# A change to a kernel

A Trainium2 kernel in raw Bass. Each change is traced through the code before it is run; then its result is given, and at the end why.

## The inputs

The reference program's inputs, by name, type and shape:

~~~text
L0_attn_h: float32 [2, 1024, 512]
L0_attn_Wq_c: float32 [512, 128]
L0_attn_Wq_up: float32 [128, 2048]
L0_attn_Wk: float32 [512, 128]
L0_attn_Wv: float32 [512, 128]
L0_attn_W_comp: float32 [8192, 128]
L0_attn_q_norm_w: float32 [128]
L0_attn_k_norm_w: float32 [128]
L0_attn_sink: float32 [16]
L0_attn_Wg: float32 [4, 512, 512]
L0_attn_Wo: float32 [2048, 512]
L0_ffn_wq_gate: int32 [1408, 512]
L0_ffn_s_gate: float32 [1408]
L0_ffn_wq_up: int32 [1408, 512]
L0_ffn_s_up: float32 [1408]
L0_ffn_wq_down: int32 [512, 1408]
L0_ffn_s_down: float32 [512]
L0_c: float32 [2, 512]
L0_wmod: float32 [512, 3072]
~~~

## The kernel

This version passes the check below. Parts that the changes do not touch are left out, as marked.

~~~python
from collections import namedtuple
from contextlib import ExitStack
from functools import partial
import concourse.bass as bass
from concourse import mybir
F32 = mybir.dt.float32
F32R = mybir.dt.float32r
U32 = mybir.dt.uint32
I32 = mybir.dt.int32
ALU = mybir.AluOpType
ACT = mybir.ActivationFunctionType
AX = mybir.AxisListType
P = 128
BATCH, SEQ, C = 2, 1024, 512
# ... lines 15 to 18 left out
CHUNKS = TILES // CHUNK
W = CHUNK * P
H, D, M = 16, 128, 16
HALF = 32
NB = SEQ // M
HG = 4
GPT = H // HG
# ... lines 26 to 29 left out
INTER = 512
# ... lines 31 to 34 left out
PLACE = (1, 2, 0) + tuple(range(3, HB))
ZERO_POINT = 128.0
# ... lines 37 to 39 left out
CUTS = 6
# ... lines 41 to 43 left out
R = P // 2
K_LOW, K_TAKE, K_INSIDE, K_CMASK = 0, R, 2 * R, 2 * R + 2 * P
# ... lines 46 to 58 left out
def build_program(nc, x_in, W_qkv, Wq_up, W_comp, q_w, k_w, sink, W_go,
                  wq_blocks, s_blocks, s_down, cond, wmod, table, out):
    with ExitStack() as whole:
# ... lines 62 to 64 left out
        bank = [banks[:, i] for i in range(8)]
# ... lines 66 to 86 left out
        norm = {"z": sb(whole, "z2", [P, CHUNK, C])}
        for name, shape in (("stats", [P, CHUNK, 6]), ("meanvar", [P, CHUNK, 2]), ("rstd", [P, CHUNK]), ("minus_half", [P, CHUNK]), ("minus_zero", [P, 1])):
            norm[name] = sb(whole, name + "2", shape)
        for name in ("stat", "var", "rs", "z_done", "tr_mm", "exact_known", "ones_read", "tiles_out"):
            norm[name] = whole.enter_context(nc.semaphore("g_" + name))
# ... lines 92 to 98 left out
        w_in = [Counter(whole.enter_context(nc.semaphore(f"w_in{h}")), 0) for h in range(AHEAD_WEIGHTS)]
        norm["h_hi"], norm["h_lo"] = (whole.enter_context(nc.semaphore(n)) for n in ("g_h_hi", "g_h_lo"))
        hi_early = whole.enter_context(nc.semaphore("hi_early"))
        mid_out = [whole.enter_context(nc.semaphore(f"mid_out{slot}")) for slot in range(2)]
        with ExitStack() as attn:
            kons = sb(attn, "kons", [P, K_PERSIST])
            low = kons[0:R, K_LOW:K_LOW + R]
            sinkb = sb(attn, "sinkb", [P, H // 2])
            sink_e = sb(attn, "sink_e", [P, H // 2])
            with ExitStack() as first:
                own = projection_buffers(sb, first)
            fold = sb(attn, "fold", [P, H, 2, C], F32R)
            wup = sb(attn, "wup", [P, 2, H * D], F32R)
            ga = sb(attn, "ga", [P, BATCH, C])
            with ExitStack() as folding:
                go_raw = sb(folding, "go_raw", [P, 4, 2 * C])
                go = sb(folding, "go", [P, 4, 2, 2 * C], F32R)
                raw_up = sb(folding, "raw_up", [P, H * D])
            with ExitStack() as scope:
                buffers = attention_buffers(sb, scope)
                sem = semaphores(nc, scope)
                front, units = front_programs(
# ... lines 121 to 153 left out
                def _(pe):
                    front.tensor(pe)
# ... lines 156 to 162 stand in the diff
    def give_back():
        nc.clear_and_free_semaphores(made)
# ... lines 165 to 171 left out
PIECES_COMP = 4
PER_PIECE = M // PIECES_COMP
# ... lines 174 to 181 stand in the diff
    under_wup = dict(raw_qkv=([P, KC, P + KV], F32), ksq=([P, CHUNK, D], F32), kn=([P, 2, CHUNK, D], F32),
                     rope_all=([P, TPB * P], F32))
    q_half, v_half, k_half = ([P, CHUNK, 2, P], F32R), ([P, CHUNK, 2, 2, P], F32R), ([P, 2, CHUNK, P], F32R)
    under_ga = dict(q_even=q_half)
    under_go_raw = dict(x_late=([P, 2, CHUNK, C], F32))
    under_go = dict(mod_cols=([P, 2, KC, C], F32), q_odd=q_half, v_odd=v_half, k_odd=k_half)
# ... lines 188 to 201 left out
def front_programs(sem, banks, bank, own, x_tok, W_qkv, W_comp, W_go, Wq_up, q_w, k_w, sink, cond, wmod,
# ... lines 203 to 220 left out
    table_in, rope_in, mod_in, w_in, small_in, late_in = map(sem, (
# ... lines 222 to 224 left out
    ring_in = [sem(f"ring_in{r}") for r in range(4)]
# ... lines 226 to 228 left out
    sink_steps, stats_done, var_done, rstd_done, z_done, hT_mm, h_done = map(sem, (
        "sink_steps", "stats_done", "var_done", "rstd_done", "z_done", "hT_mm", "h_done"))
    qc_mm, kv_mm, v_copied, k_sq, k_sum, k_rs, k_scaled, k_rope1, k_rope, kT_mm = map(sem, (
        "qc_mm", "kv_mm", "v_copied", "k_sq", "k_sum", "k_rs", "k_scaled", "k_rope1", "k_rope", "kT_mm"))
    q_hi, q_lo, k_hi, k_lo, v_hi, v_lo, v_diff, v_dhi, v_dlo, zero_stored = map(sem, (
        "q_hi", "q_lo", "k_hi", "k_lo", "v_hi", "v_lo", "v_diff", "v_dhi", "v_dlo", "zero_stored"))
    q_stored, v_stored, k_stored = ([sem(f"{name}_stored{slot}") for slot in range(2)] for name in "qvk")
    gate_out, unit_mm, sd_done = map(sem, ("gate_out", "unit_mm", "sd_done"))
    comp_mm, ck_act, ck_pe, ck_dve, ck_pool = map(sem, ("comp_mm", "ck_act", "ck_pe", "ck_dve", "ck_pool"))
    go_hi, go_lo, f_mm, f_hi, f_lo, cols_mm, gate_mm, gate_step, row_step, rows_done, cols_done = map(sem, (
        "go_hi", "go_lo", "f_mm", "f_hi", "f_lo", "cols_mm", "gate_mm", "gate_step", "row_step",
        "rows_done", "cols_done"))
    up_hi, up_lo, kqw_done, ckq_hi, ckq_lo = map(sem, ("up_hi", "up_lo", "kqw_done", "ckq_hi", "ckq_lo"))
    keys4 = banks[:, 5:7].rearrange("p b (t n) -> p (b t) n", n=KV)[:, :, 0:D]
    values4 = banks[:, 5:7].rearrange("p b (t n) -> p (b t) n", n=KV)[:, :, D:KV]
    def load_go(sp, n):
        if n >= 4:
            sp.wait_ge(go_lo, n - 3)
# ... lines 247 to 252 stand in the diff
    def stored(sp):
        sp.wait_ge(zero_stored, 16 * (2 * BATCH + 2))
        for slot in range(2):
            sp.wait_ge(q_stored[slot], 16 * CHUNKS // 2)
            sp.wait_ge(v_stored[slot], 2 * 16 * CHUNKS // 2)
            sp.wait_ge(k_stored[slot], 16 * CHUNKS // 2)
    def sync(sp):
        def load_comp(piece):
            at = slice(piece * PER_PIECE, (piece + 1) * PER_PIECE)
# ... lines 262 to 292 left out
    def scalar(act):
# ... lines 294 to 332 left out
        def value_parts(c, b):
# ... lines 334 to 337 left out
            act.activation(v_out[slot][:, :, 0, 0], v32[:, c * CHUNK + b + 1:(c + 1) * CHUNK + b + 1], ACT.Copy).then_inc(v_hi, 1)
            act.wait_ge(v_diff, c + 1)
            act.activation(v_out[slot][:, :, 1, 0], v_less[:], ACT.Copy).then_inc(v_dhi, 1)
        def store_value(c):
            act.wait_ge(v_dlo, c + 1)
            act.wait_ge(v_lo, c + 1)
            for kind, first in enumerate((c * CHUNK + c // (CHUNKS // BATCH) + 1, c * CHUNK)):
                act.dma_start(v_parts[kind][first * P:(first + CHUNK) * P].rearrange("(t p) b n -> p t (b n)", p=P),
                              v_out[c % 2][:, :, kind].rearrange("p t b n -> p t (b n)").bitcast(F32)).then_inc(v_stored[c % 2], 16)
        def key(c):
            slot = c % 2
            act.wait_ge(kT_mm, c + 1)
            if c >= 2:
                act.wait_ge(k_stored[slot], 16 * (c // 2))
            act.activation(k_out[slot][:, 0], bank[7][:].rearrange("p (t n) -> p t n", t=CHUNK),
                           ACT.Copy, scale=kqw[:, 0:1]).then_inc(k_hi, 1)
        def store_key(c, b):
# ... lines 355 to 377 stand in the diff
        channels(0, 0)
        act.dma_start(rope_all[:], table[:, K_ROPE:K_ROPE + TPB * P]).then_inc(rope_in, 16)
        act.wait_ge(sink_steps, 1)
        act.activation(sink_e[:], sink_e[:], ACT.Exp).then_inc(sink_steps, 1)
# ... lines 382 to 393 left out
                key(c - 1)
# ... lines 395 to 401 stand in the diff
            act.dma_start(k_parts[:, :, first:first + P], zeros[:].bitcast(F32)).then_inc(zero_stored, 16)
            act.dma_start(v_parts[0][first:first + P], zeros[:].bitcast(F32)).then_inc(zero_stored, 16)
        def gate_row(n):
            act.wait_ge(gate_mm, n + 1)
            act.activation(gates[:, n], bank[GATE_BANK[n]][:], ACT.Copy).then_inc(gate_out, 1)
        key(CHUNKS - 1)
        store_key(CHUNKS - 1, BATCH - 1)
# ... lines 409 to 422 stand in the diff
        act.wait_ge(ck_pe, 1)
        act.activation(ck_sq[:], bank[1][:, 0:P], ACT.Square, accum_out=cs1[:, 0:1]).then_inc(ck_act, 1)
        act.wait_ge(ck_pe, 2)
        act.activation(ckT[:], bank[2][:, 0:P], ACT.Copy).then_inc(ck_act, 1)
        act.activation(ckq[:, :, 0], bank[2][:, 0:P].rearrange("p (b n) -> p b n", b=BATCH), ACT.Copy,
                       scale=qw_col[:, 0:1]).then_inc(ckq_hi, 1)
        act.wait_ge(ck_act, 3)
        for b in range(BATCH):
# ... lines 431 to 442 stand in the diff
                              ).then_inc(zero_stored, 16)
# ... lines 444 to 450 stand in the diff
        dve.memset(minus_half[:], -0.5).then_inc(zeroed, 1)
# ... lines 452 to 460 left out
        def normalise(c):
            dve.wait_ge(var_done, CHUNK * (c + 1))
            dve.wait_ge(rstd_done, 2 * (c + 1))
            for t in range(CHUNK):
                dve.tensor_scalar(xs[c][:, t], xs[c][:, t], meanvar[:, t, 0:1], rstd[:, t, 0:1],
                                  ALU.subtract, ALU.mult).then_inc(z_done, 1)
# ... lines 467 to 475 left out
        def scale_key(c):
# ... lines 477 to 480 left out
            dve.tensor_tensor(kn[:, c % 2], keys4, kr[:].unsqueeze(2).broadcast_to([P, CHUNK, D]),
                              ALU.mult).then_inc(k_scaled, 1)
        def value(c, b):
            dve.wait_ge(v_hi, c + 1)
            dve.tensor_tensor(v_out[c % 2][:, :, 0, 1], v32[:, c * CHUNK + b + 1:(c + 1) * CHUNK + b + 1],
                              v_out[c % 2][:, :, 0, 0].bitcast(F32), ALU.subtract).then_inc(v_lo, 1)
            dve.wait_ge(v_dhi, c + 1)
            dve.tensor_tensor(v_out[c % 2][:, :, 1, 1], v_less[:], v_out[c % 2][:, :, 1, 0].bitcast(F32),
                              ALU.subtract).then_inc(v_dlo, 1)
        def key(c):
            dve.wait_ge(k_hi, c + 1)
            dve.scalar_tensor_tensor(k_out[c % 2][:, 1], bank[7][:].rearrange("p (t n) -> p t n", t=CHUNK), kqw[:, 0:1],
                                     k_out[c % 2][:, 0].bitcast(F32), ALU.mult, ALU.subtract).then_inc(k_lo, 1)
        dve.wait_ge(zeroed, 3)
        statistics(0)
        normalise(0)
# ... lines 497 to 510 stand in the diff
        for c in range(CHUNKS):
# ... lines 512 to 520 left out
                value(c, c // (CHUNKS // BATCH))
# ... lines 522 to 528 stand in the diff
        gate_steps(dve, gates[:, 0], sign, mag, ga, gate_step)
# ... lines 530 to 536 stand in the diff
        for b in range(BATCH):
            last = dve.tensor_tensor(row[:, b], row[:, b], sdrow[:], ALU.mult)
        last.then_inc(sd_done, 1)
        dve.wait_ge(ck_pool, 2)
        dve.tensor_scalar(ck_nd[:], bank[1][:, 0:P], cs1[:, 1:2], None, ALU.mult).then_inc(ck_dve, 1)
        dve.wait_ge(ck_dve, 1)
        dve.tensor_tensor(ck_nd[:], ck_nd[:], kw_row[:], ALU.mult).then_inc(ck_dve, 1)
# ... lines 544 to 557 stand in the diff
            pool.wait_ge(var_done, CHUNK * (c + 1))
# ... lines 559 to 562 left out
            pool.tensor_tensor(rstd[:, :, 0], rstd[:, :, 0], minus_half[:], ALU.pow).then_inc(rstd_done, 1)
        def key_value(c, b):
            pool.wait_ge(k_sum, c + 1)
            if c:
                pool.wait_ge(k_scaled, c)
            pool.tensor_scalar(kr[:], kss[:], 1.0 / D, RMS_EPS, ALU.mult, ALU.add).then_inc(k_rs, 1)
            pool.wait_ge(k_rs, 2 * c + 1)
            pool.tensor_tensor(kr[:], kr[:], minus_half[:], ALU.pow).then_inc(k_rs, 1)
            pool.wait_ge(v_copied, c + 1)
# ... lines 572 to 597 left out
    def tensor(pe):
# ... lines 599 to 667 left out
        def comp(m):
            pe.wait_ge(comp_in[m // PER_PIECE], 16)
            for k in range(KC):
                last = pe.matmul(bank[0][:, 0:P].rearrange("p (t n) -> p t n", n=PER), comp_raw[:, m, k],
# ... lines 672 to 695 stand in the diff
                last = pe.matmul(bank[GATE_BANK[n]][:], silu_rows[:, k], mod_two[:, n, k], start=(k == 0), stop=(k == KC - 1))
            last.then_inc(gate_mm, 1)
        pe.wait_ge(rows_done, 1)
        for m in range(M):
# ... lines 700 to 703 left out
            elif m in (3, 10):
                columns(m // 8, mod_cols[:, m // 8], range(KC // 2, KC)).then_inc(cols_mm, 1)
            elif m == 5:
                key(CHUNKS - 1)
            elif m == 6:
                pe.wait_ge(q_lo, CHUNKS)
# ... lines 710 to 738 stand in the diff
    def unit_low(dve, f):
        dve.wait_ge(f_hi, H - HG + f + 1)
        dve.tensor_tensor(fold[:, H - HG + f, 1], bank[UNIT_BANK[f]][:], fold[:, H - HG + f, 0].bitcast(F32), ALU.subtract
                          ).then_inc(f_lo, 1)
    spent = [Counter(done, CHUNKS) for done in (qc_mm, kv_mm, v_copied, k_sq, k_sum, k_scaled, q_hi, q_lo,
                                                k_hi, k_lo, v_hi, v_lo, v_diff, v_dhi, v_dlo)]
    spent += [Counter(arrived, 16) for arrived in (*comp_in, shift_in, scale_in)]
# ... lines 746 to 752 stand in the diff
    return out[:].rearrange("p (k b n) -> p k b n", k=KC, b=BATCH)[:, :, :, 0]
def repeat_rows(act, csil, silu_rows, done):
    for b in range(BATCH):
        last = act.activation(silu_rows[:, :, b * SHARE:(b + 1) * SHARE], csil[:, :, b:b + 1].broadcast_to([P, KC, SHARE]),
                              ACT.Copy)
# ... lines 758 to 770 left out
WG = HG * P
LOCAL = 3 * R
KEYS = LOCAL + NB
def attention_buffers(sb, scope):
    over_raw = dict(
        logits=([P, GPT, HG, NB + 1], F32), cs=([P, 2, HG, NB + 1], F32), prob=([P, GPT, HG, P + 1], F32), ws=([P, 2, HG], F32),
# ... lines 777 to 779 left out
        pp=([P, 2, 2, WG], F32R), both=([P, 2, 2, WG], F32R), aoT=([P, 2, 2, WG], F32R), y_t=([P, C], F32),
        x_t=([P, 2, C], F32), gap2=([P, C], F32))
    over_up = dict(v_st=([P, 2, 8, P], F32R))
    opening = dict(
        q_st=([P, 2, 2, P], F32R), rope_st=([P, 2, P], F32), k_st=([P, 2, 2, 2, KEYS], F32R),
# ... lines 785 to 791 left out
def attention_programs(sem, buffers, units, banks, bank, x_tok, x_mid, q_parts, k_parts, v_parts, ck_parts, ckq_parts, table, kons,
# ... lines 793 to 796 left out
     v_st, ss, rq, exponent, epsilon, qn, ropb, qT) = (buffers[n] for n in (
         "logits cs prob ws wr cmx csm crs squares_w flag ones pp both aoT y_t x_t pc q_st rope_st k_st v_st "
         "ss rq exponent epsilon qn ropb2 qT").split())
    minus_zero = norm["minus_zero"]
    sq = arena[:, CHUNK * C:CHUNK * C + HG * D].rearrange("p (h d) -> p h d", h=HG)
# ... lines 802 to 811 left out
    Q, T, O, Y = bank[4:8]
    T_COMP, T_PROBS = bank[2:4]
    S = banks[:, 0:2].rearrange("p b (u n) -> p (b u) n", n=KEYS)
# ... lines 815 to 823 left out
    NEVER = -1e30
# ... lines 825 to 845 left out
    def steps(engine, *operations, alone=(0,), late=None, after=None):
# ... lines 847 to 862 left out
        for r in range(DEPTH):
# ... lines 864 to 869 stand in the diff
        if since(count):
            engine.wait_ge(s[name], count)
    def tensor(pe):
        def three(out, pairs, start=True, stop=True):
            n = len(pairs)
            for q, (lhs, rhs) in enumerate(pairs):
                for u, (a, b) in enumerate(((0, 0), (0, 1), (1, 0))):
                    last = pe.matmul(out, lhs[a], rhs[b], start=start and q == 0 and u == 0,
                                     stop=stop and q == n - 1 and u == 2)
# ... lines 879 to 897 stand in the diff
            if opening(g, 0):
                pe.wait_ge(units.f_lo, 2 * HG + 2)
            heads = T[:].rearrange("p (a h n) -> p h a n", a=2, n=R)
# ... lines 901 to 906 stand in the diff
            wait(pe, "tanhed", g.n(1))
            wait(pe, "c_log", g.n(1))
            if opening(g, 0):
                pe.wait_ge(units.f_lo, HG + 2)
            for u in range(HG):
                keys = k_st[:, g.tile_slot, u // 2]
                query_parts = [qT[:, g.slot, part, u * P:(u + 1) * P] for part in range(2)]
                seen = slice(0, LOCAL + g.blocks)
                last = three(S[:, u, seen], [(query_parts, (keys[:, 0, seen], keys[:, 1, seen]))])
            last.then_inc(s["sc_mm"], 1)
        def transpose_probs(g):
            wait(pe, "p_nrm", g.n())
# ... lines 919 to 935 stand in the diff
            wait(pe, "ao_lo", g.n(1))
            if opening(g, 0):
                pe.wait_ge(units.f_lo, H - HG + 3)
            vs, ps = v_st[:, g.tile_slot], pp[:, g.slot]
            for half in range(2):
                cols = slice(half * WG // 2, (half + 1) * WG // 2)
# ... lines 942 to 944 left out
        def other_values(g):
# ... lines 946 to 949 left out
            for half in range(2):
                cols = slice(half * WG // 2, (half + 1) * WG // 2)
# ... lines 952 to 970 left out
        def first_transposes():
# ... lines 972 to 981 left out
            pe.matmul(Q[:, 0:1], ones[:], flag[:, 1:2], start=True, stop=True).then_inc(s["flag_mm"], 1)
        def first_products():
            pe.wait_ge(hi_early, 1)
            pe.wait_ge(norm["h_hi"], 2 * 2)
            for w in (1, 0):
                for k in range(KC):
# ... lines 988 to 990 left out
                    cols = slice(w * C + k * P, w * C + (k + 1) * P)
                    for x in range(2 if k < KC - 1 else 1):
                        pe.matmul(bank[w][:], w_hi[:, PLACE[0], cols], norm["hT"][0][:, x, k], start=(k == 0 and x == 0), stop=False)
        steps(pe, (0, query), (3, transpose_probs), (2, scores), (3, transpose_compressed), (4, project_first),
              (1, transpose_query), (3, window_values), (4, project_second), (3, other_values), alone=EVERY,
# ... lines 996 to 1007 stand in the diff
        def compressed_high(g):
            wait(act, "cT_mm", g.n())
            wait(act, "cv_mm", g.n(2))
            for pair in range(2):
                last = act.activation(by_pair(both[R:P, g.slot, HIGH])[:, :, pair],
# ... lines 1013 to 1033 stand in the diff
        def tanh(g):
            wait(act, "pT_mm", g.n(GPT))
            if g.starts_batch:
                before = kons[:, K_INSIDE + P:K_INSIDE + 2 * P].rearrange("p (u n) -> p u n", u=2)
                act.activation(prob[:, g.j, 0:2, R:P], before, ACT.Copy, scale=0.0)
            wait(act, "merged", g.n())
            for units, keys in window(g):
# ... lines 1041 to 1060 left out
        def weight_squares(g):
# ... lines 1062 to 1065 left out
            if n >= 0:
# ... lines 1067 to 1070 left out
                act.activation(piece, piece.bitcast(I32), ACT.Square, bias=minus_zero[:, 0:1],
                               accum_out=squares_w[:, bass.ds(g.m * CUTS + n, 1)]).then_inc(s["w_squared"], 1)
# ... lines 1073 to 1082 left out
        load_words(0)
        steps(act, (4, out_high), (3, probs_high), (0, squares), (3, compressed_high), (2, tanh), (2, exp), (0, weight_squares),
# ... lines 1085 to 1093 stand in the diff
            mask = kons[:, K_CMASK:K_PERSIST].rearrange("p (u n) -> p u n", u=HG)[:, :, first:first + g.blocks]
            dve.scalar_tensor_tensor(logits[:, g.j, :, 0:g.blocks], S_COMP[:, :, 0:g.blocks], LENGTH * SCALE, mask,
                                     ALU.mult, ALU.add).then_inc(s["c_log"], 1)
        def merge(g):
            take = kons[:, K_TAKE:K_TAKE + R].bitcast(U32).unsqueeze(1).broadcast_to([P, HG, R])
            dve.copy_predicated(S_OLD, take, S_NEW).then_inc(s["merged"], 1)
        def compressed_max(g):
            wait(dve, "c_log", g.n())
            wait(dve, "c_sub", g.n(2))
            if g.starts_batch:
                wait(dve, "c_wide", 1 + (g.c + 1 if g.m else 0))
# ... lines 1105 to 1111 stand in the diff
        def compressed_low(g):
            wait(dve, "cT_hi", g.n())
            for pair in range(2):
                last = dve.tensor_tensor(by_pair(both[R:P, g.slot, LOW])[:, :, pair],
                                         T_COMP[half_rows(pair), 0:2 * P].rearrange("p (a n) -> p a n", n=P),
                                         by_pair(both[R:P, g.slot, HIGH].bitcast(F32))[:, :, pair], ALU.subtract)
            last.then_inc(s["cT_lo"], 1)
        def masked_low(g):
            wait(dve, "p_lo", g.n())
            dve.tensor_tensor(both[0:R, g.slot, LOW].rearrange("p (h n) -> p h n", n=R),
                              pp[0:R, g.slot, LOW].bitcast(F32).rearrange("p (h n) -> p h n", n=R),
                              low.unsqueeze(1).broadcast_to([R, WG // R, R]), ALU.mult).then_inc(s["pm_lo"], 1)
# ... lines 1124 to 1140 stand in the diff
            wait(dve, "c_sum", g.n())
            wait(dve, "c_nrm", g.n(2))
            dve.reciprocal(crs[:, g.slot], csm[:, g.slot]).then_inc(s["c_rec"], 1)
        def window_sum(g):
            wait(dve, "exped", g.n())
            if g.starts_batch:
                inside = kons[:, K_INSIDE:K_INSIDE + R].unsqueeze(1).broadcast_to([P, HG, R])
                merged = prob[:, g.j, :, 0:R]
                dve.tensor_tensor(merged, merged, inside, ALU.mult).then_inc(s["w_masked"], 1)
                wait(dve, "w_masked", g.c + 1 + GPT * FIRST_OF_BATCH.index(g.m))
            dve.tensor_reduce(ws[:, g.slot], prob[:, g.j], AX.X, ALU.add).then_inc(s["w_sum"], 1)
# ... lines 1152 to 1155 left out
        def tile_out(g):
            if g.j == GPT - 1:
                wait(dve, "wp_mm", g.n())
                wait(dve, "x_done", g.tile() * 2)
                dve.tensor_tensor(y_t[:], Y[:], ga[:, bass.ds(g.tile() // TPB, 1), :].rearrange("p b c -> p (b c)"),
# ... lines 1161 to 1177 stand in the diff
            dve.bn_stats(norm["stats"][:, t], xs_ffn[:, 0, t]).then_inc(norm["stat"], 1)
        def first_means():
# ... lines 1180 to 1182 left out
        def first_normal(tiles):
            dve.wait_ge(norm["rs"], 2)
            for t in tiles:
                dve.tensor_scalar(norm["z"][:, t], xs_ffn[:, 0, t], norm["meanvar"][:, t, 0:1], norm["rstd"][:, t:t + 1],
                                  ALU.subtract, ALU.mult).then_inc(norm["z_done"], 1)
# ... lines 1188 to 1217 left out
    def gpsimd(pool):
# ... lines 1219 to 1236 left out
        def hide_blocks(g):
            if isinstance(g.m, int) and g.m * UNROLL + g.c in range(GROUPS // BATCH - GPT, GROUPS // BATCH):
                wait(pool, "c_sub", g.n())
                pool.memset(logits[:, g.j, :, PER:NB], NEVER).then_inc(s["c_wide"], 1)
        def over(g, lo, n):
            return rope_st[:, g.tile_slot, lo:lo + n].unsqueeze(1).broadcast_to([P, HG, n])
        def rotate(g):
            wait(pool, "q_sc", g.n())
            wait(pool, "q_rope", g.n(1))
            wait(pool, f"rope_in{g.tile_slot}", g.loaded())
            x = qn[:, g.slot]
# ... lines 1248 to 1250 left out
        def rotate_rest(g):
            x = qn[:, g.slot]
            wait(pool, "q_r1", g.n(1, 3) + 2)
# ... lines 1254 to 1259 stand in the diff
            pool.tensor_tensor(pc[:, g.slot].rearrange("p (h n) -> p h n", h=HG), cs[:, g.slot, :, 0:NB],
                               crs[:, g.slot].unsqueeze(2).broadcast_to([P, HG, NB]), ALU.mult
                               ).then_inc(s["c_nrm"], 1)
        def over_sum_last(g):
            wait(pool, "w_rec", g.n())
            h = HG - 1
            pool.tensor_tensor(prob[:, g.j, h, 0:P], prob[:, g.j, h, 0:P], wr[:, g.slot, h:h + 1].broadcast_to([P, P]), ALU.mult
# ... lines 1267 to 1269 left out
        def add_tile(g):
            if g.j == GPT - 1:
                slot = g.tile_slot
                wait(pool, "y_st", g.tiles())
                wait(pool, f"x_in{slot}", g.loaded(32))
                add_half(slot, slice(0, C // 2))
# ... lines 1276 to 1284 stand in the diff
            pool.wait_ge(norm["rs"], 1)
            pool.tensor_tensor(norm["rstd"][:], norm["rstd"][:], norm["minus_half"][:], ALU.pow).then_inc(norm["rs"], 1)
        steps(pool, (3, masked_high), (0, square_sum), (0, rsqrt), (2, compressed_less_max), (2, over_sum_last),
              (2, hide_blocks), (5, add_tile), (6, add_rest), (0, rotate), (2, compressed_over_sum), (0, rotate_rest), alone=(0, FIRST_OF_BATCH[1] - 1, FIRST_OF_BATCH[1], NORMAL_BODY), late={(NORMAL_BODY, CHUNK + 1): first_deviation})
    def sync(sp):
# ... lines 1290 to 1292 left out
        def load_keys(t, slot):
# ... lines 1294 to 1297 left out
            sp.dma_start(rope_st[:, slot], table[:, bass.ds(K_ROPE + (t % TPB) * P, P)]).then_inc(s[f"rope_in{slot}"], 16)
# ... lines 1299 to 1321 left out
        def stored(slot, nth):
# ... lines 1323 to 1378 left out
def feed_forward_programs(spent, bank, x_mid, out_tok, ident, arena, xs, x_in, wq_words, sg, row, modT, inexact,
# ... lines 1380 to 1383 left out
    z, stats, meanvar, rstd, minus_half, minus_zero = (norm[n] for n in (
# ... lines 1385 to 1391 left out
    GU, Y = bank[0:4], bank[4:8]
# ... lines 1393 to 1400 left out
        for slot in range(2):
# ... lines 1402 to 1420 left out
        for slot in range(2):
            sp.wait_ge(x_out[slot].sem, x_out[slot].start + 16 * (CHUNKS // 2 - 1 + CHUNK))
    def tensor(pe):
# ... lines 1424 to 1453 left out
        def chunks(passes):
            for c in range(CHUNKS):
                for h in range(HB):
# ... lines 1457 to 1466 left out
                    for w in (1, 0):
                        if w == 0 and ahead:
                            pe.wait_ge(h_hi, 2 * (KC * (c + 1) + h - AHEAD) + 2)
                        for k in range(KC):
                            if h == 0 and w == 1:
                                pe.wait_ge(h_lo, KC * c + k + 1)
                            for q, (a, x) in enumerate(passes):
                                if n == 0 and q < 2 and (k, q) != (KC - 1, 1):
                                    continue
                                cols = slice(w * C + k * P, w * C + (k + 1) * P)
# ... lines 1477 to 1521 left out
    def vector(dve):
        def weight_low(h):
# ... lines 1524 to 1527 left out
            at = PLACE[h]
# ... lines 1529 to 1619 left out
def _table(np):
# ... lines 1621 to 1623 left out
    at = (r % (R // M)) * M + r // (R // M)
# ... lines 1625 to 1646 left out
def _layouts(np, inputs):
# ... lines 1648 to 1659 left out
    go = np.stack([wg, wo], axis=3).reshape(P, groups * INTER // P, 2 * C)
# ... lines 1661 to 1683 left out
~~~

## The check

Each version is built for the chip and then run in the instruction-level simulator with its race detector on. The run must end, and the outputs must be finite and agree with the reference within bounds. A version can fail by a data race, a semaphore race, a deadlock, NaN or inf, wrong values, a read of memory that it has not written, or a refusal by the build. The simulator fills memory that was never written with NaN and refuses most reads of bytes that still belong to an earlier tile.

## Change 1, to the kernel above

~~~diff
--- before.py
+++ after.py
@@ -156,7 +156,7 @@
                     attention.tensor(pe)
                     feed_forward.tensor(pe)
 Programs = namedtuple("Programs", "sync scalar vector gpsimd tensor")
-Units = namedtuple("Units", "load_rest stored late_in rope_in sink_steps up_lo go_lo f_lo sd_done unit high low spent")
+Units = namedtuple("Units", "load_rest stored late_in rope_in sink_steps up_lo go_lo f_lo sd_done unit high low rest_steps rest_high rest_low spent")
 Counter = namedtuple("Counter", "sem start")
 def semaphores(nc, scope, prefix=""):
     made = []
@@ -174,8 +174,8 @@
 SHARE = P // BATCH
 STEPS = 16
 GATE_BANK = (4, 3)
-UNIT_BANK = (2, 3, 6, 7)
-UNIT_FREE = (7, 8, 11, 12)
+UNIT_BANK = (3, 2, 6, 7)
+UNIT_FREE = (8, 7, 11, 12)
 KV = 2 * D
 def projection_buffers(sb, scope):
     under_fold = dict(hT=([P, KC, TILES, P], F32), comp_raw=([P, M, KC, D], F32))
@@ -247,6 +247,49 @@
         else:
             sp.wait_ge(hT_mm, KC * (3 + n // 2))
         sp.dma_start(go_raw[:, n % 4], W_go[:, n]).then_inc(ring_in[n % 4], 16)
+    def go_high(act, n):
+        act.wait_ge(ring_in[n % 4], 16 * (n // 4) + 16)
+        if n < 2:
+            act.wait_ge(cols_mm, n + 1)
+        if n == 2:
+            act.wait_ge(q_stored[1], 16 * CHUNKS // 2)
+            act.wait_ge(v_stored[1], 2 * 16 * CHUNKS // 2)
+            act.wait_ge(k_stored[1], 16 * CHUNKS // 2)
+        if n >= 4:
+            act.wait_ge(f_mm, n - 3)
+        act.activation(go[:, n % 4, 0], go_raw[:, n % 4], ACT.Copy).then_inc(go_hi, 1)
+    def fold_high(act, g):
+        act.wait_ge(f_mm, 4 * (g + 1))
+        if g == 0:
+            act.wait_ge(comp_mm, 1)
+        for f in range(HG):
+            act.activation(fold[:, g * HG + f, 0], bank[fold_bank(g) + f][:], ACT.Copy).then_inc(f_hi, 1)
+    def go_low(dve, n):
+        dve.wait_ge(go_hi, n + 1)
+        dve.tensor_tensor(go[:, n % 4, 1], go_raw[:, n % 4], go[:, n % 4, 0].bitcast(F32), ALU.subtract).then_inc(go_lo, 1)
+    def fold_low(dve, g):
+        for f in range(HG):
+            dve.wait_ge(f_hi, HG * g + f + 1)
+            dve.tensor_tensor(fold[:, g * HG + f, 1], bank[fold_bank(g) + f][:], fold[:, g * HG + f, 0].bitcast(F32),
+                              ALU.subtract).then_inc(f_lo, 1)
+    def fold_step(pe, n):
+        g, i = n // 4, n % 4
+        pe.wait_ge(go_lo, n + 1)
+        if n == 0:
+            pe.wait_ge(k_scaled, CHUNKS)
+            pe.wait_ge(v_copied, CHUNKS)
+            pe.wait_ge(k_lo, CHUNKS)
+            pe.wait_ge(gate_out, 2)
+        for f in range(HG):
+            if i == 0 and g == 1 and f == 0:
+                pe.wait_ge(ck_dve, 3)
+                pe.wait_ge(ckq_lo, 1)
+            if i == 0 and g >= 2:
+                pe.wait_ge(f_lo, HG * (g - 2) + f + 1)
+            for u, (a, b) in enumerate(((0, 0), (0, 1), (1, 0))):
+                last = pe.matmul(bank[fold_bank(g) + f][:], go[:, n % 4, a, f * P:(f + 1) * P], go[:, n % 4, b, C:2 * C],
+                                 start=(i == 0 and u == 0), stop=(i == 3 and u == 2))
+        last.then_inc(f_mm, 1)
     def load_rest(sp):
         for n in range(STEPS - HG, STEPS):
             load_go(sp, n)
@@ -355,23 +398,6 @@
             act.wait_ge(k_lo, c + 1)
             act.dma_start(k_parts[:, :, (c * CHUNK + b + 1) * P:((c + 1) * CHUNK + b + 1) * P],
                           k_out[c % 2][:].rearrange("p a t n -> p a (t n)").bitcast(F32)).then_inc(k_stored[c % 2], 16)
-        def go_high(n):
-            act.wait_ge(ring_in[n % 4], 16 * (n // 4) + 16)
-            if n < 2:
-                act.wait_ge(cols_mm, n + 1)
-            if n == 2:
-                act.wait_ge(q_stored[1], 16 * CHUNKS // 2)
-                act.wait_ge(v_stored[1], 2 * 16 * CHUNKS // 2)
-                act.wait_ge(k_stored[1], 16 * CHUNKS // 2)
-            if n >= 4:
-                act.wait_ge(f_mm, n - 3)
-            act.activation(go[:, n % 4, 0], go_raw[:, n % 4], ACT.Copy).then_inc(go_hi, 1)
-        def fold_high(g):
-            act.wait_ge(f_mm, 4 * (g + 1))
-            if g == 0:
-                act.wait_ge(comp_mm, 1)
-            for f in range(HG):
-                act.activation(fold[:, g * HG + f, 0], bank[fold_bank(g) + f][:], ACT.Copy).then_inc(f_hi, 1)
         act.wait_ge(kqw_done, 1)
         act.wait_ge(zeroed, 2)
         batch = lambda c: c // (CHUNKS // BATCH)
@@ -395,7 +421,7 @@
         store_key(CHUNKS - 2, BATCH - 1)
         value_parts(CHUNKS - 1, BATCH - 1)
         store_value(CHUNKS - 1)
-        go_high(0)
+        go_high(act, 0)
         act.dma_start(kons[:], table[:, 0:K_PERSIST]).then_inc(rope_in, 16)
         for b in range(BATCH):
             first = b * (TPB + 1) * P
@@ -409,14 +435,14 @@
         gate_row(0)
         act.wait_ge(late_in, 16)
         act.activation(wup[:, 0], raw_up[:], ACT.Copy).then_inc(up_hi, 1)
-        go_high(1)
+        go_high(act, 1)
         act.wait_ge(cols_mm, 2)
         act.activation(modT2[:, 0:KC], bank[1][:, 0:2 * KC].rearrange("p (k b) -> p k b", b=BATCH), ACT.Copy
                        ).then_inc(cols_done, 1)
         act.activation(modT2[:, KC:2 * KC], bank[1][:, 2 * KC:4 * KC].rearrange("p (k b) -> p k b", b=BATCH),
                        ACT.Identity, bias=1.0).then_inc(cols_done, 1)
-        go_high(2)
-        go_high(3)
+        go_high(act, 2)
+        go_high(act, 3)
         gate_row(1)
         act.wait_ge(comp_mm, 1)
         act.activation(ck_raw[:], bank[0][:, 0:P], ACT.Copy).then_inc(ck_act, 1)
@@ -431,12 +457,12 @@
             for half in range(2):
                 last = act.activation(ck_dup[:, b, half], ckT[:, b * NB:(b + 1) * NB], ACT.Copy)
         last.then_inc(ck_act, 1)
-        go_high(4)
+        go_high(act, 4)
         act.wait_ge(ck_pe, 3)
         act.activation(ck_pad[:, :, 0], bank[3][:, 0:BATCH * P].rearrange("p (b n) -> p b n", b=BATCH), ACT.Copy
                        ).then_inc(ck_act, 1)
-        for n in range(5, STEPS):
-            go_high(n)
+        for n in range(5, STEPS - 2):
+            go_high(act, n)
             if n == 5:
                 act.wait_ge(ck_dve, 3)
                 act.dma_start(ck_parts.rearrange("b p a n -> p b a n"), ck_pad[:].bitcast(F32)
@@ -444,7 +470,7 @@
                 act.wait_ge(ckq_lo, 1)
                 act.dma_start(ckq_parts.rearrange("b p a n -> p b a n"), ckq[:].bitcast(F32)).then_inc(zero_stored, 16)
             if n % 4 == 3:
-                fold_high(n // 4 - 1)
+                fold_high(act, n // 4 - 1)
     def vector(dve):
         dve.memset(zeros[:].bitcast(F32), 0.0).then_inc(zeroed, 1)
         dve.memset(v32[:, 0:BATCH * (TPB + 1):TPB + 1], 0.0).then_inc(zeroed, 1)
@@ -497,14 +523,6 @@
         dve.wait_ge(small_in, 16 * 5)
         dve.tensor_tensor(kqw[:], kw_col[:], qw_col[:], ALU.mult).then_inc(kqw_done, 1)
         dve.tensor_scalar(sink_e[:], sinkb[:], SINK_LIMIT, None, ALU.min).then_inc(sink_steps, 1)
-        def go_low(n):
-            dve.wait_ge(go_hi, n + 1)
-            dve.tensor_tensor(go[:, n % 4, 1], go_raw[:, n % 4], go[:, n % 4, 0].bitcast(F32), ALU.subtract).then_inc(go_lo, 1)
-        def fold_low(g):
-            for f in range(HG):
-                dve.wait_ge(f_hi, HG * g + f + 1)
-                dve.tensor_tensor(fold[:, g * HG + f, 1], bank[fold_bank(g) + f][:], fold[:, g * HG + f, 0].bitcast(F32),
-                                  ALU.subtract).then_inc(f_lo, 1)
         statistics(1)
         query(0)
         normalise(1)
@@ -522,7 +540,7 @@
             if c >= 1:
                 key(c - 1)
         value(CHUNKS - 1, BATCH - 1)
-        go_low(0)
+        go_low(dve, 0)
         key(CHUNKS - 1)
         dve.wait_ge(gate_out, 1)
         dve.wait_ge(q_stored[0], 16 * CHUNKS // 2)
@@ -530,7 +548,7 @@
         dve.wait_ge(up_hi, 1)
         dve.tensor_tensor(wup[:, 1], raw_up[:], wup[:, 0].bitcast(F32), ALU.subtract).then_inc(up_lo, 1)
         for n in range(1, 4):
-            go_low(n)
+            go_low(dve, n)
         dve.wait_ge(gate_out, 2)
         gate_steps(dve, gates[:, 1], sign, mag, row, row_step)
         dve.wait_ge(small_in, 16 * 6)
@@ -544,14 +562,14 @@
         dve.wait_ge(ckq_hi, 1)
         dve.scalar_tensor_tensor(ckq[:, :, 1], bank[2][:, 0:P].rearrange("p (b n) -> p b n", b=BATCH), qw_col[:, 0:1],
                                  ckq[:, :, 0].bitcast(F32), ALU.mult, ALU.subtract).then_inc(ckq_lo, 1)
-        go_low(4)
+        go_low(dve, 4)
         dve.wait_ge(ck_act, 5)
         dve.tensor_tensor(ck_pad[:, :, 1], bank[3][:, 0:BATCH * P].rearrange("p (b n) -> p b n", b=BATCH),
                           ck_pad[:, :, 0].bitcast(F32), ALU.subtract).then_inc(ck_dve, 1)
-        for n in range(5, STEPS):
-            go_low(n)
+        for n in range(5, STEPS - 2):
+            go_low(dve, n)
             if n % 4 == 3:
-                fold_low(n // 4 - 1)
+                fold_low(dve, n // 4 - 1)
     def gpsimd(pool):
         pool.wait_ge(zeroed, 3)
         def inverse_deviation(c):
@@ -672,24 +690,6 @@
                                  halves[:, k, :, m * PER:(m + 1) * PER], start=(m == 0 and k == 0), stop=(m == M - 1 and k == KC - 1))
             if m == M - 1:
                 last.then_inc(comp_mm, 1)
-        def fold_step(n):
-            g, i = n // 4, n % 4
-            pe.wait_ge(go_lo, n + 1)
-            if n == 0:
-                pe.wait_ge(k_scaled, CHUNKS)
-                pe.wait_ge(v_copied, CHUNKS)
-                pe.wait_ge(k_lo, CHUNKS)
-                pe.wait_ge(gate_out, 2)
-            for f in range(HG):
-                if i == 0 and g == 1 and f == 0:
-                    pe.wait_ge(ck_dve, 3)
-                    pe.wait_ge(ckq_lo, 1)
-                if i == 0 and g >= 2:
-                    pe.wait_ge(f_lo, HG * (g - 2) + f + 1)
-                for u, (a, b) in enumerate(((0, 0), (0, 1), (1, 0))):
-                    last = pe.matmul(bank[fold_bank(g) + f][:], go[:, n % 4, a, f * P:(f + 1) * P], go[:, n % 4, b, C:2 * C],
-                                     start=(i == 0 and u == 0), stop=(i == 3 and u == 2))
-            last.then_inc(f_mm, 1)
         def gate_rows(n, arrived, count):
             pe.wait_ge(arrived, count)
             for k in range(KC):
@@ -710,29 +710,41 @@
                 gate_rows(0, w_in, 32)
             elif m == 12:
                 gate_rows(1, mod_in, 16 * BATCH + 16)
-        fold_step(0)
+        fold_step(pe, 0)
         pe.wait_ge(ck_act, 1)
         pe.wait_ge(cols_done, 2)
         pe.transpose(bank[1][:, 0:P], ck_raw[:], ident).then_inc(ck_pe, 1)
-        fold_step(1)
+        fold_step(pe, 1)
         pe.wait_ge(ck_dve, 2)
         pe.transpose(bank[2][:, 0:P], ck_nd[:], ident).then_inc(ck_pe, 1)
-        fold_step(2)
+        fold_step(pe, 2)
         pe.wait_ge(ck_act, 4)
         for b in range(BATCH):
             last = pe.transpose(bank[3][:, b * P:(b + 1) * P], ck_dup[:, b].rearrange("p h n -> p (h n)"), ident)
         last.then_inc(ck_pe, 1)
-        for n in range(3, STEPS - HG):
-            fold_step(n)
-    def unit(pe, f):
+        for n in range(3, STEPS - HG - 2):
+            fold_step(pe, n)
+    def rest_steps(pe):
+        for n in range(STEPS - HG - 2, STEPS - HG):
+            fold_step(pe, n)
+    def rest_high(act):
+        for n in range(STEPS - 2, STEPS):
+            go_high(act, n)
+        fold_high(act, GPT - 2)
+    def rest_low(dve):
+        for n in range(STEPS - 2, STEPS):
+            go_low(dve, n)
+        fold_low(dve, GPT - 2)
+    def unit(pe, f, steps=range(HG)):
         g = GPT - 1
         pe.wait_ge(f_lo, UNIT_FREE[f])
-        for i in range(HG):
+        for i in steps:
             pe.wait_ge(go_lo, HG * g + i + 1)
             for u, (a, b) in enumerate(((0, 0), (0, 1), (1, 0))):
                 last = pe.matmul(bank[UNIT_BANK[f]][:], go[:, i, a, f * P:(f + 1) * P], go[:, i, b, C:2 * C],
                                  start=(i == 0 and u == 0), stop=(i == HG - 1 and u == 2))
-        last.then_inc(unit_mm, 1)
+        if steps[-1] == HG - 1:
+            last.then_inc(unit_mm, 1)
     def unit_high(act, f):
         act.wait_ge(unit_mm, f + 1)
         act.activation(fold[:, H - HG + f, 0], bank[UNIT_BANK[f]][:], ACT.Copy).then_inc(f_hi, 1)
@@ -746,7 +758,7 @@
     spent += [Counter(arrived, 16) for arrived in cols_in]
     spent += [Counter(csil_done, 1)]
     return Programs(sync, scalar, vector, gpsimd, tensor), Units(
-        load_rest, stored, late_in, rope_in, sink_steps, up_lo, go_lo, f_lo, sd_done, unit, unit_high, unit_low, spent)
+        load_rest, stored, late_in, rope_in, sink_steps, up_lo, go_lo, f_lo, sd_done, unit, unit_high, unit_low, rest_steps, rest_high, rest_low, spent)
 def fold_bank(g):
     return 0 if g % 2 else 4
 def wide_column(out):
@@ -864,6 +876,8 @@
             step(BODIES, r)
             if after and r in after:
                 after[r]()
+    def query_bank(g):
+        return T_COMP if opening(g, 0) else Q
     def opening(g, c):
         return g.starts_batch and g.m == 0 and g.c == c
     def wait(engine, name, count):
@@ -879,19 +893,20 @@
             return last
         def query(g):
             if opening(g, 0):
-                units.unit(pe, 0)
                 pe.wait_ge(units.up_lo, 1)
+                pe.wait_ge(units.f_lo, HG + 3)
+            elif opening(g, 1):
                 pe.wait_ge(units.f_lo, 2 * HG + 1)
-            if opening(g, 3):
-                units.unit(pe, 3)
             wait(pe, f"q_in{g.tile_slot}", g.loaded())
             wait(pe, "q_sc", g.n(1))
             cols = slice(g.j * WG, (g.j + 1) * WG)
-            three(Q[:], [((q_st[:, g.tile_slot, 0], q_st[:, g.tile_slot, 1]), (wup[:, 0, cols], wup[:, 1, cols]))]
+            three(query_bank(g)[:], [((q_st[:, g.tile_slot, 0], q_st[:, g.tile_slot, 1]), (wup[:, 0, cols], wup[:, 1, cols]))]
                   ).then_inc(s["q_mm"], 1)
-            for c, f in ((0, 1), (1, 2)):
-                if opening(g, c):
-                    units.unit(pe, f)
+            if opening(g, 0):
+                units.rest_steps(pe)
+                units.unit(pe, 0)
+            elif opening(g, 3):
+                units.unit(pe, 3, range(HG // 2))
         def transpose_query(g):
             wait(pe, "q_rope", g.n())
             wait(pe, "qT_lo", g.n(1))
@@ -901,6 +916,9 @@
             for h in range(HG):
                 last = pe.transpose(heads[:, h], qn[:, g.slot, h], ident)
             last.then_inc(s["qT_mm"], 1)
+            for c, f in ((0, 1), (1, 2)):
+                if opening(g, c):
+                    units.unit(pe, f)
         def scores(g):
             wait(pe, "qT_lo", g.n())
             wait(pe, f"k_in{g.tile_slot}", g.loaded(64))
@@ -919,17 +937,21 @@
             wait(pe, "p_nrm3", g.n())
             wait(pe, "p_lo", g.n(1))
             if opening(g, 0):
-                pe.wait_ge(units.f_lo, H - HG + 2)
+                pe.wait_ge(units.f_lo, H - HG + 1)
             for h in range(HG):
                 last = pe.transpose(T_PROBS[:, h * P:(h + 1) * P], prob[:, g.j, h, 0:P], ident)
             last.then_inc(s["pT_mm"], 1)
         def transpose_compressed(g):
             wait(pe, "c_nrm", g.n())
             wait(pe, "cT_lo", g.n(1))
+            if opening(g, 0):
+                pe.wait_ge(units.f_lo, H - HG + 2)
             for pair in range(2):
                 cols = slice(pair * P, (pair + 1) * P)
                 last = pe.transpose(T_COMP[:, cols], pc[:, g.slot, cols], ident)
             last.then_inc(s["cT_mm"], 1)
+            if opening(g, 0):
+                units.unit(pe, 3, range(HG // 2, HG))
         def window_values(g):
             wait(pe, f"v_in{g.tile_slot}", g.loaded(80))
             wait(pe, "p_lo", g.n())
@@ -996,12 +1018,14 @@
               after={2: first_transposes, 4: first_products})
     def scalar(act):
         def out_high(g):
+            if opening(g, 0):
+                units.high(act, 3)
             wait(act, "cv_mm", g.n())
             wait(act, "wp_mm", g.n(2))
             act.activation(by_head(aoT[:, g.slot, 0]), by_unit(O[:]), ACT.Copy).then_inc(s["ao_hi"], 1)
         def probs_high(g):
             if opening(g, 0):
-                units.high(act, 3)
+                units.high(act, 2)
             wait(act, "pT_mm", g.n())
             wait(act, "cv_mm", g.n(2))
             act.activation(pp[:, g.slot, HIGH], T_PROBS[:], ACT.Copy).then_inc(s["p_hi"], 1)
@@ -1013,21 +1037,20 @@
                                       T_COMP[half_rows(pair), 0:2 * P].rearrange("p (a n) -> p a n", n=P), ACT.Copy)
             last.then_inc(s["cT_hi"], 1)
         def squares(g):
-            if opening(g, 0):
-                units.high(act, 0)
+            for c, f in ((1, 0), (2, 1)):
+                if opening(g, c):
+                    units.high(act, f)
             wait(act, "q_mm", g.n())
             wait(act, "q_ms", g.n(2))
             for h in range(HG):
-                last = act.activation(sq[:, h], Q[:, h * D:(h + 1) * D], ACT.Square, accum_out=ss[:, g.slot, h:h + 1])
+                last = act.activation(sq[:, h], query_bank(g)[:, h * D:(h + 1) * D], ACT.Square, accum_out=ss[:, g.slot, h:h + 1])
             last.then_inc(s["q_sq"], 1)
             if opening(g, 0):
-                units.high(act, 1)
+                units.rest_high(act)
         def query_high(g):
             wait(act, "qT_mm", g.n())
             wait(act, "sc_mm", g.n(2))
             act.activation(qT[:, g.slot, 0], T[:], ACT.Copy).then_inc(s["qT_hi"], 1)
-            if opening(g, 0):
-                units.high(act, 2)
         def compressed_exp(g):
             wait(act, "c_sub", g.n())
             act.activation(cs[:, g.slot], cs[:, g.slot], ACT.Exp).then_inc(s["c_exp"], 1)
@@ -1085,9 +1108,13 @@
               (1, query_high), (2, over_sum), (2, compressed_exp), alone=FIRST_OF_BATCH, after={3: first_channels})
     def vector(dve):
         def out_low(g):
+            if opening(g, 0):
+                units.low(dve, 3)
             wait(dve, "ao_hi", g.n())
             dve.tensor_tensor(by_head(aoT[:, g.slot, 1]), by_unit(O[:]), by_head(aoT[:, g.slot, 0].bitcast(F32)), ALU.subtract).then_inc(s["ao_lo"], 1)
         def compressed_logits(g):
+            if opening(g, 0):
+                units.low(dve, 1)
             wait(dve, "sc_mm", g.n())
             wait(dve, "c_sub", g.n(4))
             first = NB - g.blocks
@@ -1105,7 +1132,7 @@
             dve.tensor_reduce(cmx[:, g.slot], logits[:, g.j], AX.X, ALU.max).then_inc(s["c_max"], 1)
         def probs_low(g):
             if opening(g, 0):
-                units.low(dve, 3)
+                units.low(dve, 2)
             wait(dve, "p_hi", g.n())
             dve.tensor_tensor(pp[:, g.slot, LOW], T_PROBS[:], pp[:, g.slot, HIGH].bitcast(F32), ALU.subtract
                               ).then_inc(s["p_lo"], 1)
@@ -1124,17 +1151,16 @@
         def query_low(g):
             wait(dve, "qT_hi", g.n())
             dve.tensor_tensor(qT[:, g.slot, 1], T[:], qT[:, g.slot, 0].bitcast(F32), ALU.subtract).then_inc(s["qT_lo"], 1)
-            if opening(g, 0):
-                units.low(dve, 2)
         def scale_query(g):
-            if opening(g, 0):
+            if opening(g, 1):
                 units.low(dve, 0)
             wait(dve, "q_rs", g.n())
             wait(dve, "qT_mm", g.n(2))
-            dve.tensor_tensor(qn[:, g.slot], Q[:].rearrange("p (h d) -> p h d", h=HG),
+            dve.tensor_tensor(qn[:, g.slot], query_bank(g)[:].rearrange("p (h d) -> p h d", h=HG),
                               rq[:, g.slot].unsqueeze(2).broadcast_to([P, HG, D]), ALU.mult).then_inc(s["q_sc"], 1)
             if opening(g, 0):
-                units.low(dve, 1)
+                units.rest_low(dve)
+                constants()
         def compressed_sum(g):
             wait(dve, "c_exp", g.n())
             dve.tensor_reduce(csm[:, g.slot], cs[:, g.slot], AX.X, ALU.add).then_inc(s["c_sum"], 1)
@@ -1161,17 +1187,18 @@
                                   ALU.mult).then_inc(s["y_st"], 1)
         dve.wait_ge(units.rope_in, 32)
         dve.wait_ge(units.sink_steps, 2)
-        dve.wait_ge(units.go_lo, STEPS)
         dve.memset(exponent[:], -0.5).then_inc(s["consts"], 1)
         dve.memset(epsilon[:], D * RMS_EPS).then_inc(s["consts"], 1)
-        for sums, sinks, at in ((logits, sinkb, NB), (prob, sink_e, P)):
-            dve.tensor_copy(sums[:].rearrange("p g (a b) n -> p g a b n", a=2)[:, :, :, :, at],
-                            sinks[:].rearrange("p (g b) -> p g b", b=2).unsqueeze(2).broadcast_to([P, GPT, 2, 2])
-                            ).then_inc(s["consts"], 1)
-        dve.memset(minus_zero[:], -ZERO_POINT).then_inc(s["consts"], 1)
-        dve.memset(ones[:], 1.0).then_inc(s["consts"], 1)
-        dve.memset(norm["minus_half"][:], -0.5).then_inc(s["consts"], 1)
-        wait(dve, "consts", 7)
+        def constants():
+            dve.wait_ge(units.go_lo, STEPS)
+            for sums, sinks, at in ((logits, sinkb, NB), (prob, sink_e, P)):
+                dve.tensor_copy(sums[:].rearrange("p g (a b) n -> p g a b n", a=2)[:, :, :, :, at],
+                                sinks[:].rearrange("p (g b) -> p g b", b=2).unsqueeze(2).broadcast_to([P, GPT, 2, 2])
+                                ).then_inc(s["consts"], 1)
+            dve.memset(minus_zero[:], -ZERO_POINT).then_inc(s["consts"], 1)
+            dve.memset(ones[:], 1.0).then_inc(s["consts"], 1)
+            dve.memset(norm["minus_half"][:], -0.5).then_inc(s["consts"], 1)
+            wait(dve, "consts", 7)
         def first_statistics(t):
             if t == 0:
                 dve.wait_ge(xs_in[0], 16)
@@ -1254,6 +1281,9 @@
             pool.tensor_tensor(x[:, :, 0:2 * HALF], x[:, :, 0:2 * HALF], over(g, 0, 2 * HALF), ALU.mult).then_inc(s["q_r1"], 1)
             wait(pool, "q_r1", g.n(per=3))
             pool.tensor_tensor(x[:, :, 0:2 * HALF], x[:, :, 0:2 * HALF], ropb[:], ALU.add).then_inc(s["q_rope"], 1)
+            if opening(g, 0):
+                pool.wait_ge(units.go_lo, STEPS)
+                pool.memset(logits[:, :, :, 0:NB], NEVER).then_inc(s["c_wide"], 1)
         def compressed_over_sum(g):
             wait(pool, "c_rec", g.n())
             wait(pool, "cT_mm", g.n(2))
@@ -1276,9 +1306,7 @@
         def add_rest(g):
             if g.j == GPT - 1:
                 add_half(g.tile_slot, slice(C // 2, C))
-        pool.wait_ge(units.go_lo, STEPS)
-        pool.memset(logits[:, :, :, 0:NB], NEVER).then_inc(s["c_wide"], 1)
-        wait(pool, "consts", 7)
+        wait(pool, "consts", 2)
         def first_deviation():
             pool.wait_ge(norm["var"], CHUNK)
             pool.tensor_scalar(norm["rstd"][:], norm["meanvar"][:, :, 1], 1.0, LN_EPS, ALU.mult, ALU.add).then_inc(norm["rs"], 1)
~~~

### Trace

1. Hunks in order.
- `Units` gains `rest_steps`, `rest_high`, `rest_low`.
- `UNIT_BANK` (2,3,6,7) becomes (3,2,6,7), and `UNIT_FREE` follows as (8,7,11,12).
- `go_high`, `fold_high`, `go_low`, `fold_low` and `fold_step` move to the outer function with the engine as an argument. The front loops stop at `STEPS - 2` for go and at step 9 for fold.
- `unit` takes a subset of its steps.
- `query_bank`: the first query goes to `T_COMP` (bank 2), not `Q` (bank 4).
- The `units.*` calls and the `f_lo` thresholds move on PE, ACT and DVE.
- `constants()` moves into `scale_query(0)`. The Pool memset of `logits` moves into `rotate_rest(0)`, and Pool waits `consts` 2 instead of 7.

2. Which bank becomes free when? `return 0 if g % 2 else 4` puts group 0 in banks 4–7, group 1 in 0–3 and group 2 in 4–7. Group 1 gives `f_lo` 5..8 for banks 0..3, so bank 2 is free at 7 and bank 3 at 8. Group 2 gives 9..12 for banks 4..7, so bank 6 is free at 11 and bank 7 at 12. `UNIT_FREE` matches. `query(0)` waits `HG + 3` = 7 for bank 2, and `query(1)` waits 9 for bank 4. `transpose_query(0)` waits 10 for bank 5.

3. Does the cut front loop leave its counts reachable? Front ACT and DVE run n = 5..13. `go_high(13)` needs `f_mm` 10, and front PE does steps 0..9, so 10 is reached. The remaining folds, groups 0 and 1, run at n = 7 and 11. `rest_steps` then does n = 10 and 11, needing `go_lo` 11 and 12, both given by the front. `go_high(14)` and `go_high(15)` need `f_mm` 11 and 12, which `rest_steps` gives. `load_go(15)` needs `go_lo` 12. Group 2 accumulation stays open in banks 4–7 between steps 9 and 10; `query(0)` in between starts a group in bank 2. The Trainium skill's PSUM page limits the `first_mm` clear to the output's own bank and quadrants, so those partial sums survive.

4. Start-up cycle? PE step 0: `query(0)`, `rest_steps`, `unit(0)`, which waits `go_lo` 16. ACT: `squares(0)` needs only `q_mm`, then `rest_high`. DVE: `scale_query(0)` needs `q_rs` from Pool, then `rest_low` gives `go_lo` 15, 16 and `f_lo` 9..12. Pool `rotate(0)` needs `q_sc`; `rsqrt` and `square_sum` before it need `exponent`/`epsilon`, which are counts 1 and 2 of `consts`. Nothing here waits on `unit(0)`. Closed on the printed lines; the ACT prologue is left out.

5. Later unit order. PE: unit 1 in step 1 after `transpose_query(0)`; unit 2 in step 2; unit 3 steps 0–1 in step 3 after `query(3)`, and steps 2–3 after `transpose_compressed(0)`. ACT: `squares(1)` does high 0, `squares(2)` high 1, `probs_high(0)` high 2, `out_high(0)` high 3, so `f_hi` runs 13..16 in order. DVE puts low 0 in `scale_query(1)`, then low 1, 2, 3 in `compressed_logits(0)`, `probs_low(0)`, `out_low(0)`. Each wait is met by an earlier pipeline step. `unit_mm` is incremented once for unit 3, since only `steps[-1] == HG - 1` fires.

6. Bank 2 is the query's, then unit 1's. Can unit 1 overwrite query data still being read? Unit 1 follows `wait(pe, "q_rope", g.n())` for group 0. `q_rope` follows `q_sc`, whose DVE read of bank 2 followed the ACT squares through `q_rs`. Closed. Bank 3: `transpose_probs(0)` waits 13, which is low 0. Bank 2 again: `transpose_compressed(0)` waits 14, which is low 1. Bank 6: 15, low 2.

7. Bank 7 (`Y`): low 3 used to precede `p_lo`, which `window_values(0)` waits on; now it precedes `ao_lo`. Can `project_first(0)` write `Y` while DVE reads bank 7? If that projection waits `ao_lo`, the read is ordered. If it waits only `ao_hi`, ACT's read is ordered but DVE's need not be. Its waits are in left-out lines, so this stays open.

8. Do attention tiles overwrite `go` while unit 3 reads it? `go` takes 4·2·1024·4 = 32768 bytes. `pp`, `both`, `aoT` are 8192 each and `y_t`, `x_t`, `gap2` are 2048 + 4096 + 2048, so also 32768; the overlay looks exact. Each `go[:, i]` is 8192 bytes, so `pp` would cover i = 0, `both` i = 1, `aoT` i = 2 and the rest i = 3. `probs_high(0)` writes `pp` after `pT_mm`, and those transposes follow unit 3's first half on PE; the Trainium skill's TensorE page states that matmuls complete in program order. `both` is written after `pT_mm` too. `aoT` is written in `out_high(0)` after high 3, hence after `unit_mm` 4. Closed for these. The load of `x_t` is in left-out lines.

9. Do `logits` and `prob` overwrite `go_raw` early? `constants` waits `go_lo` 16 before its copies, and Pool waits it before its memset. `tanh(0)` may write `prob` before its `merged` wait. In ACT step 2 it follows `squares(2)`, whose high 1 needs `unit_mm` 2, and the units waited `go_lo` 16. Closed.

10. The moved memset of `logits[:, :, :, 0:NB]` comes after the `q_rope` increment. Can `compressed_logits(0)` write first and be wiped? It waits `sc_mm`, not `c_wide`. `scores(0)` follows `query(2)` on PE, which waits `q_sc` for group 1. `scale_query(1)` waits `q_rs` for group 1, and Pool's `rsqrt` of step 1 stands after `rotate_rest(0)` in Pool order. The Trainium skill's GPSIMD page warns that Pool instructions are no barrier between cores, but each core takes them in order and completion needs all eight. The later completion therefore implies that of the memset. Closed. The sink column `NB` is disjoint from it.

11. `consts` 2 on Pool: who protects `minus_half`? `first_deviation` waits `norm["var"]`, raised by DVE long after `wait(dve, "consts", 7)`. `minus_zero` is read by ACT in `weight_squares`; the guard's `n` is left out. From ACT step 2 on, `q_mm` of group 2 already follows `q_sc` of group 1, hence `constants`. No printed line shows an earlier read.

12. Weighing. Printed counts, banks and overlays agree, and the split of unit 3 fits the byte layout. The riskiest new access is the late Pool memset, closed by `wait(pe, "q_sc", g.n(1))` together with `wait(dve, "q_rs", g.n())`. The remaining doubt is low 3 against the first write of `Y`, a possible PSUM race. The forecast is a pass, with a data race as the main alternative.

Verdict before the run: it passes the check (chance of passing: 62 in 100).

### Result

The version passed the check. It also gave the right result on a Trainium2 chip.

## Why change 1 passed

A near version failed with a data race:

~~~text
RaceCondition: Single-core race (core 0)
READ(go) without proper synchronization with prior op WRITE(pp) which is DVE instruction #152, but this READ is only synchronized with DVE instructions through #150.
Prior Instruction I-2609 : DVE TensorTensor wait:S[a_p_hi]>=1 out=[dt.float32r@pp_set+512:[[2048, 128], [1, 512]]] in=[dt.float32@banks_set+1536:[[4096, 128], [1, 512]], dt.float32@pp_set:[[2048, 128], [1, 512]]] op=AluOpType.subtract  update:S[a_p_lo]++1
[cut]
~~~

From that version to this one:

~~~diff
--- before.py
+++ after.py
@@ -736,13 +736,14 @@
             go_low(dve, n)
         fold_low(dve, GPT - 2)
-    def unit(pe, f):
+    def unit(pe, f, steps=range(HG)):
         g = GPT - 1
         pe.wait_ge(f_lo, UNIT_FREE[f])
-        for i in range(HG):
+        for i in steps:
             pe.wait_ge(go_lo, HG * g + i + 1)
             for u, (a, b) in enumerate(((0, 0), (0, 1), (1, 0))):
                 last = pe.matmul(bank[UNIT_BANK[f]][:], go[:, i, a, f * P:(f + 1) * P], go[:, i, b, C:2 * C],
                                  start=(i == 0 and u == 0), stop=(i == HG - 1 and u == 2))
-        last.then_inc(unit_mm, 1)
+        if steps[-1] == HG - 1:
+            last.then_inc(unit_mm, 1)
     def unit_high(act, f):
         act.wait_ge(unit_mm, f + 1)
@@ -905,4 +906,6 @@
                 units.rest_steps(pe)
                 units.unit(pe, 0)
+            elif opening(g, 3):
+                units.unit(pe, 3, range(HG // 2))
         def transpose_query(g):
             wait(pe, "q_rope", g.n())
@@ -949,5 +952,5 @@
             last.then_inc(s["cT_mm"], 1)
             if opening(g, 0):
-                units.unit(pe, 3)
+                units.unit(pe, 3, range(HG // 2, HG))
         def window_values(g):
             wait(pe, f"v_in{g.tile_slot}", g.loaded(80))
~~~

The easiest place to break was `go`, which `unit` still reads while attention writes `pp` over it. The message shows that overlay: a READ of `go` is not ordered after DVE instruction #152, I-2609, which waits `S[a_p_hi]>=1` and increments `a_p_lo`. That is `probs_low` writing the LOW part of slot 0.

In the near version all of `units.unit(pe, 3)` stood after `transpose_compressed(0)`, hence after `transpose_probs(0)` had raised `pT_mm`. `probs_high` and then `probs_low` could already be writing `pp`. The READ is likely a unit 3 matmul with i = 0; the message does not name it.

Here `units.unit(pe, 3, range(HG // 2))` stands in `query(3)`. The PE list puts `(0, query)` before `(3, transpose_probs)`, so i = 0 and 1 are read before those transposes. The Trainium skill's TensorE page says matmuls start and complete in program order, so `pT_mm` implies these reads are done, and `probs_high` waits on it.

The second half reads i = 2 and 3. `aoT`, likely over i = 2, is written by `out_high(0)` after `units.high(act, 3)`. That waits `unit_mm`, which `if steps[-1] == HG - 1` raises for unit 3 only with the last step. The deciding rule, that bytes may be reused only after their ordered last read, comes from the message and the code.

The trace in hindsight. Step 8 decided it: it named `pp` over `go` and closed it by unit 3's first half standing before the transposes. Its byte sums recount: 32768 each, 8192 per `go[:, i]`. The exact placement was inferred from sizes, with part of the overlay left out; the near message confirms only that `pp` and `go` overlap.

Step 5 is false in "Each wait is met by an earlier pipeline step": `window_values(0)` waits `f_lo` 15, given by low 2 in `probs_low(0)`. Low 2 waits the `f_hi` that high 2 raises in `(3, probs_high)`, the same step as `(3, window_values)`.

Step 7's doubt about `Y`, and step 8's about the `x_t` load, rested on left-out lines. The passing run shows no such race in the simulator. Step 4 left the ACT prologue open; the run ended.

To carry over. When matmuls that read an old buffer are delayed among later work, check each read slice against the first writer of the tensor laid over it, and split the matmul group if the first slices are reused earlier than the last.
